# A change to a kernel

A Trainium2 kernel in raw Bass. Each change is traced through the code before it is run; then its result is given, and at the end why.

## The inputs

From the reference program:

~~~python
kernel_name = 'mk_adj_resnorm_d2_adj_r2_546a28'
_drawn_inputs = setup_inputs
def setup_inputs(seed: int=0):
    np.random.seed(seed)
    _w = jnp.asarray
    def _rec_inputs():
        import jax
        import jax.numpy as jnp
        _gk = jax.random.key(seed)
        x = -0.0004776 + 1.001 * jax.random.normal(jax.random.fold_in(_gk, 1), (1354, 512), jnp.float32)
        _a = jax.random.bernoulli(jax.random.fold_in(_gk, 2), 0.00295421, (1354, 1354))
        _a = jnp.logical_or(_a, jnp.eye(1354, dtype=bool))
        _af = _a.astype(jnp.float32)
        adj = _af
        return (x, adj)
    x, adj = _rec_inputs()
    def _L0_gnn_setup():
        import jax, jax.numpy as jnp
        import numpy as np
        N, H, E, HEADS = (1500, 512, 10000, 8)
        DK = H // HEADS
        key = jax.random.key(seed)
        k1, k2, k3, k4 = jax.random.split(key, 4)
        inst_feature = jax.random.normal(k1, (N, H), dtype=jnp.float32)
        rel_pair_index = jax.random.randint(k2, (E, 2), 0, N, dtype=jnp.int64)
        agg = jnp.zeros((N, N), dtype=jnp.float32)
        agg = agg.at[rel_pair_index[:, 0], rel_pair_index[:, 1]].set(1.0)
        agg = agg.at[jnp.arange(N), jnp.arange(N)].set(1.0)
        std = float(np.sqrt(2.0 / (H + DK)))
        Wq = jax.random.normal(k3, (H, H), dtype=jnp.float32) * std
        Wk = jax.random.normal(k4, (H, H), dtype=jnp.float32) * std
        bq = jnp.zeros((H,), dtype=jnp.float32)
        bk = jnp.zeros((H,), dtype=jnp.float32)
        return {'inst_feature': inst_feature, 'aggregator_matrix': agg, 'rel_pair_index': rel_pair_index, 'Wq': Wq, 'bq': bq, 'Wk': Wk, 'bk': bk}
    _L0_gnn_all = _L0_gnn_setup()
    _L0_gnn_in = {k: v for k, v in _L0_gnn_all.items() if k in ('rel_pair_index', 'Wq', 'bq', 'Wk', 'bk')}
    del _L0_gnn_all
    def _L1_gnn_setup():
        import jax, jax.numpy as jnp
        import numpy as np
        N = 4096
        IN_FEATURES = 512
        OUT_FEATURES = 512
        key = jax.random.key(seed)
        k_x, k_adj, k_w, k_b = jax.random.split(key, 4)
        x = jax.random.normal(k_x, (N, IN_FEATURES), dtype=jnp.float32)
        adj = jax.random.uniform(k_adj, (N, N), dtype=jnp.float32)
        stdv = 1.0 / np.sqrt(OUT_FEATURES)
        weight = jax.random.uniform(k_w, (IN_FEATURES, OUT_FEATURES), dtype=jnp.float32, minval=-stdv, maxval=stdv)
        bias = jax.random.uniform(k_b, (OUT_FEATURES,), dtype=jnp.float32, minval=-stdv, maxval=stdv)
        return {'x': x, 'adj': adj, 'weight': weight, 'bias': bias}
    _L1_gnn_all = _L1_gnn_setup()
    _L1_gnn_in = {k: v for k, v in _L1_gnn_all.items() if k in ('weight', 'bias')}
    del _L1_gnn_all
    return {'x': x, 'adj': adj, 'L0_gnn_rel_pair_index': _L0_gnn_in['rel_pair_index'], 'L0_gnn_Wq': _L0_gnn_in['Wq'], 'L0_gnn_bq': _L0_gnn_in['bq'], 'L0_gnn_Wk': _L0_gnn_in['Wk'], 'L0_gnn_bk': _L0_gnn_in['bk'], 'L1_gnn_weight': _L1_gnn_in['weight'], 'L1_gnn_bias': _L1_gnn_in['bias']}
def setup_inputs(seed=0):
    import zlib
    import numpy as np
    out = dict(_drawn_inputs(seed))
    spreads = {'L0_gnn_bq': (0.0, 2.0), 'L0_gnn_bk': (0.0, 2.0)}
    factors = {'L0_gnn_Wq': 40.394, 'L0_gnn_Wk': 46.139, 'L1_gnn_bias': 3.95}
    for name, (base, spread) in spreads.items():
        noise = np.random.default_rng([zlib.crc32(name.encode()), seed]).standard_normal(out[name].shape)
        drawn = base * np.exp(spread * noise) if base else spread * noise
        out[name] = jnp.asarray(drawn.astype(out[name].dtype))
    for name, factor in factors.items():
        out[name] = (out[name] * factor).astype(out[name].dtype)
    return out
~~~

## The kernel

This version passes the check below. Parts that the changes do not touch are left out, as marked.

~~~python
import numpy as np
import concourse.bass as bass
from concourse import mybir
from contextlib import ExitStack
N = 1354
H = 512
E = 10000
HEADS = 8
DK = H // HEADS
P = 128
T = (N + P - 1) // P
LAST = N - (T - 1) * P
NP = T * P
KF = H // P
EP = P
EC = -(-E // EP)
SLOTS = 64
TOP = 8
# ... lines 19 to 27 left out
CASTS_AFTER = {0: (4,), 1: (5,), 2: (6,), 3: (7, 8), 4: (9,), 5: (10,)}
LOOKS_IN = {8: (0, 1, 2, 3), 9: (4, 5, 6, 7)}
LOOK_AT = (0, 3, 6, 9)
# ... lines 31 to 36 stand in the diff
LAST_PARTS = ((0, 320), (320, H))
OUTS = 6
EARLY = 2
RING = 3
YS = 4
GW = H + 2
XS = 64.0
WS = 256.0
# ... lines 45 to 49 left out
FAR = 4096.0
GONE = -1e30
def resnorm_graph(nc, x, adj, pairs, pairs_left, b_qk, w1, b1, adj_t, adj_cols, wq_t, wk_t, adj_diag, out):
    f32, f16, bf16, i32 = mybir.dt.float32, mybir.dt.float16, mybir.dt.bfloat16, mybir.dt.int32
    i16, u8 = mybir.dt.int16, mybir.dt.uint8
    ALU, ACT, AX = mybir.AluOpType, mybir.ActivationFunctionType, mybir.AxisListType
    width = [P] * (T - 1) + [LAST]
    with ExitStack() as ctx:
        def sb(name, shape, dt=f32):
            return ctx.enter_context(nc.sbuf_tensor(name, shape, dt))
        def sem(name):
            return ctx.enter_context(nc.semaphore(name))
# ... lines 62 to 67 stand in the diff
        x_sb = sb("x_sb", [P, T, H])
        xs = sb("xs", [P, 2, T, H], f16)
        x1s = sb("x1s", [P, 2, T, H], f16)
        adjT = sb("adjT", [P, T, NP], f16)
# ... lines 72 to 78 stand in the diff
        whl = sb("whl", [P, 2, KF, H], f16)
        bias_col = sb("bias_col", [P, 2, KF])
        bias_q = sb("bias_q", [P, KF])
        xd = sb("xd", [P, 2, H])
        y = sb("y", [P, 2, H])
# ... lines 84 to 87 left out
        onehot = sb("onehot", [P, P * TOP], f16)
        stackL = sb("stackL", [P, NP], f16)
        bit_eye = sb("bit_eye", [P, T, WP + 1], f16)
        fold_eye = sb("fold_eye", [P, WP], f16)
# ... lines 92 to 98 stand in the diff
        below16 = sb("below16", [P, P], f16)
        slot_of = sb("slot_of", [P, P], f16)
        slot_no = sb("slot_no", [P, P, TOP], f16)
        earlier = sb("earlier", [P, SLOTS])
        col_no = sb("col_no", [P, NP], f16)
# ... lines 104 to 106 left out
        ed_i = sb("ed_i", [P, EC, 2], i32)
# ... lines 108 to 144 left out
        total = sb("total", [P, 1])
# ... lines 146 to 148 left out
        slot = sb("slot", [P, 16])
        slot_i = sb("slot_i", [P, 2], i32)
        count_i = sb("count_i", [P, 1], i32)
        raw = wraw[:, :]
        at = 0
# ... lines 154 to 159 left out
        subs16 = spread.bitcast(f16)
        spread_bf = spread.bitcast(bf16).rearrange("p (a h g) -> p a h g", a=2, h=HEADS)
        vsame16 = vsame.bitcast(f16)[:, 0:P]
        head_of = take(2)
        gsub, q, kk, dx1 = map(take, (GW, H, H, H))
        xsT, xoT, kT_slots = (take(KF * SLOTS) for _ in range(3))
        xsT, xoT = (a.bitcast(f16).rearrange("p (a n) -> p a n", a=2) for a in (xsT, xoT))
        qk = take(KF * P).rearrange("p (k two g) -> p k two g", k=KF, two=2)
        score = take(HEADS * EXTRA).rearrange("p (h g) -> p h g", h=HEADS)
# ... lines 169 to 175 stand in the diff
        d_prob, d_share = flat_stage[:, 0:N], flat_stage[:, N:2 * N]
        d_shareT = flat_stage[:, 2 * N:2 * N + NP].rearrange("p (k i) -> p k i", k=T)
        d_xT, d_qT = y[:, 0, :], y[:, 1, :]
        d_x1, d_y = xd[:, 0, :], xd[:, 1, :]
        x32 = xs[:, :, :, :].rearrange("p a t h -> p (a t h)").bitcast(f32).rearrange("p (t h) -> p t h", t=T)
        kT = x1s[:, :, :, :].rearrange("p a t h -> p (a t h)").bitcast(f32).rearrange("p (k i) -> p k i", k=KF)
# ... lines 182 to 184 left out
        tr = [ctx.enter_context(nc.psum_tensor(f"tr{i}", [P, 512], f32)) for i in range(3)]
# ... lines 186 to 188 left out
        edges_loaded, left_loaded, w1_loaded, wq_loaded, wk_loaded, bias_loaded = map(sem, ("edges_loaded", "left_loaded", "w1_loaded", "wq_loaded", "wk_loaded", "bias_loaded"))
        x_loaded = [sem(f"x_loaded{i}") for i in range(4)]
        adj_loaded = [sem(f"adj_loaded{i}") for i in range(RING)]
        diag_loaded, counts_stored, idx_ready, edges_looked_up = map(sem, ("diag_loaded", "counts_stored", "idx_ready", "edges_looked_up"))
        row_stored, col_stored, row_spread, col_spread = map(sem, ("row_stored", "col_stored", "row_spread", "col_spread"))
        y_stored = [sem(f"y_stored{i}") for i in range(YS)]
        pad_zeroed, consts, slot_consts, late_consts, bit_eye_ready = map(sem, ("pad_zeroed", "consts", "slot_consts", "late_consts", "bit_eye_ready"))
        dve_step, pool_step, edges_split = map(sem, ("dve_step", "pool_step", "edges_split"))
        x_hi, x_lo, w1_hi, w1_lo = map(sem, ("x_hi", "x_lo", "w1_hi", "w1_lo"))
        first_cast, adj_cast, words_done, words_folded, table_ready = map(sem, ("first_cast", "adj_cast", "words_done", "words_folded", "table_ready"))
        first_loaded = [sem(f"first_loaded{i}") for i in range(len(FIRST_PARTS))]
        hot_ready, looked, picked, selected = map(sem, ("hot_ready", "looked", "picked", "selected"))
        sums_done, coefs_ready = map(sem, ("sums_done", "coefs_ready"))
        y_ready, stats_ready, x1_ready, x1_hi, x1_lo = map(sem, ("y_ready", "stats_ready", "x1_ready", "x1_hi", "x1_lo"))
        mix_done, mix_hi, mix_lo, keys_ready, dots_done = map(sem, ("mix_done", "mix_hi", "mix_lo", "keys_ready", "dots_done"))
        moments_ready, root_ready, slot_moments, slot_root = map(sem, ("moments_ready", "root_ready", "slot_moments", "slot_root"))
        top_ready, top_found, flags_ready, numbered, many_ready, many_counted, onehot_ready, compacted = map(sem, ("top_ready", "top_found", "flags_ready", "numbered", "many_ready", "many_counted", "onehot_ready", "compacted"))
        count_ready = sem("count_ready")
        slot_idx_ready, xsub_in, xobj_in, gsub_in = map(sem, ("slot_idx_ready", "xsub_in", "xobj_in", "gsub_in"))
        spread_ready, subs_spread, same_ready = map(sem, ("spread_ready", "subs_spread", "same_ready"))
# ... lines 209 to 217 stand in the diff
        general_in, rows_in, general_step, early_read = map(sem, ("general_in", "rows_in", "general_step", "early_read"))
        turn = sem("turn")
        out_stored = [sem(f"out_stored{i}") for i in range(4)]
        last_stored = [sem(f"last_stored{i}") for i in range(2)]
        block = ctx.enter_context(nc.Block())
        def rows(ap2d, t):
            return ap2d[t * P:t * P + width[t], :]
        KEYS = 1
        KEY_TURNS = 5
        ROWS = KEYS + T * KEY_TURNS
        HEAD_TURNS = 4
        TAIL = 5 + HEADS * HEAD_TURNS
        ROW_TURNS = TAIL + 9
        HALVES = ROWS + T * ROW_TURNS
        MIX = HALVES + 1
        MIX_TURNS = 2
        FINISHED = MIX + KF * MIX_TURNS
# ... lines 235 to 241 stand in the diff
            for t in range(T):
                sp.dma_start(x32[0:width[t], t, :], rows(x, t)).then_inc(general_in, 16)
            sp.wait_ge(map_clear, 1)
            for t in range(T):
                sp.dma_start(rows(live_map, t), d_adj[0:width[t]]).then_inc(map_zeroed, 16)
            sp.wait_ge(map_marked, 16 * EC)
            for t in range(T):
                sp.wait_ge(turn, ROWS + t * ROW_TURNS)
                sp.dma_start(d_adj[0:width[t]], rows(adj, t)).then_inc(rows_in, 16)
                sp.dma_start(d_live[0:width[t]], rows(live_map, t)).then_inc(rows_in, 16)
            sp.wait_ge(turn, FINISHED)
        def general_pool(pool):
            pool.wait_ge(map_idx_ready, 1)
            pool.wait_ge(map_zeroed, 16 * T)
            for c in range(EC):
                nc.gpsimd.indirect_dma_start(
                    out=live_flat, out_offset=bass.IndirectOffsetOnAxis(ap=ed_idx[0:EP, c:c + 1], axis=0),
                    in_=ones[0:EP, 0:1], in_offset=None, bounds_check=N * N - 1, oob_is_err=False).then_inc(map_marked, 16)
                pool.wait_ge(map_marked, 16 * (c + 1))
            pool.wait_ge(turn, FINISHED)
        def general_pe(pe):
            mm = nc.tensor.matmul
            with pe.Fori(0, T) as t:
                at = KEYS + t * KEY_TURNS
                pe.wait_ge(turn, at + 1)
# ... lines 267 to 275 left out
            with pe.Fori(0, T) as t:
                at = ROWS + t * ROW_TURNS
# ... lines 278 to 312 left out
        def general_act(act):
            A = nc.scalar
            with act.Fori(0, T) as t:
                at = KEYS + t * KEY_TURNS
# ... lines 317 to 322 left out
            with act.Fori(0, T) as t:
                at = ROWS + t * ROW_TURNS
                act.wait_ge(turn, at + 2)
                A.copy(d_xT, tr[0][:, :]).then_inc(turn, 1)
                act.wait_ge(turn, at + 4)
# ... lines 328 to 330 left out
                for h in range(HEADS):
                    act.wait_ge(turn, at + 5 + HEAD_TURNS * h + 2)
                    A.activation(d_prob, d_score, ACT.Exp, bias=d_s[:, 4:5], accum_out=d_s[:, 7:8])
                    A.activation(d_s[:, 8:10], d_s[:, 5:7], ACT.Exp).then_inc(turn, 1)
                act.wait_ge(turn, at + TAIL + 2)
# ... lines 336 to 339 left out
                act.wait_ge(turn, at + TAIL + 5)
                A.activation(d_st[:, 10:11], d_st[:, 7:8], ACT.Sqrt, bias=eps[:]).then_inc(turn, 1)
                act.wait_ge(turn, at + TAIL + 7)
                A.activation(d_x1, d_y, ACT.Identity, bias=d_st[:, 9:10], scale=d_st[:, 8:9]).then_inc(turn, 1)
            act.wait_ge(turn, FINISHED)
        def general_dve(dve):
# ... lines 346 to 349 left out
            def step(ins):
                nonlocal k
                k += 1
                ins.then_inc(general_step, 1)
                dve.wait_ge(general_step, base + k)
# ... lines 355 to 360 stand in the diff
            V.memset(d_adj, 0.0).then_inc(map_clear, 1)
            V.memset(d_live, 0.0).then_inc(turn, 1)
            dve.wait_ge(general_in, 16 * T)
            done = k
            with dve.Fori(0, T) as t:
                at = KEYS + t * KEY_TURNS
                dve.wait_ge(turn, at)
                V.tensor_copy(d_x, x32[:, bass.ds(t, 1), :].rearrange("p o h -> p (o h)")).then_inc(turn, 1)
            s = d_s
            with dve.Fori(0, T) as t:
                base = done + t * ROW_STEPS
                k = 0
                at = ROWS + t * ROW_TURNS
                dve.wait_ge(turn, at)
# ... lines 375 to 385 left out
                for h in range(HEADS):
# ... lines 387 to 401 left out
                    if h == 0:
                        ins = V.tensor_scalar(d_share, d_prob, s[:, 14:15], None, ALU.mult)
                    else:
                        ins = V.scalar_tensor_tensor(d_share, d_prob, s[:, 14:15], d_share, ALU.mult, ALU.add)
# ... lines 406 to 429 left out
            V.memset(mix[:, :, :, N:NP], 0.0).then_inc(turn, 1)
            with dve.Fori(0, KF) as f:
                base = done + T * (ROW_STEPS + 2) + f * 3
                k = 0
                at = MIX + f * MIX_TURNS
                dve.wait_ge(turn, at + 1)
                for b, (i, j) in enumerate(SPANS):
                    high = mix[:, 0, bass.ds(f, 1), i:j].rearrange("p o i -> p (o i)")
                    low = mix[:, 1, bass.ds(f, 1), i:j].rearrange("p o i -> p (o i)")
# ... lines 439 to 444 left out
        def last_bank(half):
            return (out_bank(T - 1), tr[0])[half]
        def sum_bank(i):
            return (acc[0], acc[1], tr[2])[i % 3]
        def mix_bank(u):
# ... lines 450 to 455 stand in the diff
        def _(sp):
            sp.dma_start(ed_i[:], pairs.rearrange("(p c) two -> p c two", p=EP)).then_inc(edges_loaded, 16)
            for g, (a, b) in enumerate(FIRST_PARTS):
                sp.dma_start(stage[:, 0:2, a * P:b * P],
                             adj_t[0:2].rearrange("t p c -> p t c")[:, :, a * P:b * P]).then_inc(first_loaded[g], 16)
                if g < 3:
                    sp.dma_start(x_sb[:, a:b, :], x[a * P:b * P, :].rearrange("(t p) h -> p t h", p=P)).then_inc(x_loaded[g], 16)
            sp.dma_start(x_sb[:, T - 2, :], rows(x, T - 2)).then_inc(x_loaded[3], 16)
            sp.dma_start(x_sb[0:64, T - 1, :], x[(T - 1) * P:(T - 1) * P + 64, :]).then_inc(x_loaded[3], 16)
            sp.wait_ge(pad_zeroed, 1)
            sp.dma_start(x_sb[64:LAST, T - 1, :], x[(T - 1) * P + 64:N, :]).then_inc(x_loaded[3], 16)
            def load_adj(t):
                if t >= RING + 2:
                    sp.wait_ge(adj_cast, t - RING - 1)
# ... lines 470 to 488 left out
            sp.dma_start(bias_col[:, :, :], b_qk).then_inc(bias_loaded, 16)
            sp.wait_ge(adj_cast, T - 2)
# ... lines 491 to 498 stand in the diff
                sp.wait_ge(z_normed, n + 1)
                sp.dma_start(rows(out, t), y4(n)[0:width[t]]).then_inc(out_stored[n % 4], 16)
            sp.wait_ge(z_normed, T)
            sp.wait_ge(z_half_normed, 1)
            sp.dma_start(rows(out, OUT_ORDER[-1])[0:64, :], y4(T - 1)[0:64, :]).then_inc(last_stored[0], 16)
            for b in range(4):
                sp.wait_ge(out_stored[b], 16 * len(range(b, T - 1, 4)))
            for half in range(2):
                sp.wait_ge(last_stored[half], 16)
        @block.gpsimd
        def _(pool):
            nc.gpsimd.memset(x_sb[64:P, T - 1, :], 0.0).then_inc(pad_zeroed, 1)
# ... lines 511 to 513 left out
            nc.gpsimd.memset(ones[:], 1.0).then_inc(pool_step, 1)
# ... lines 515 to 530 left out
            nc.gpsimd.memset(earlier[:], 1.0).then_inc(late_consts, 1)
            for half in range(2):
                pool.wait_ge(late_consts, 1 + half)
                part = earlier[64 * half:64 * half + 64, :]
                nc.gpsimd.affine_select(out=part, in_=part, compare_op=ALU.is_gt, fill=0.0,
                                        base=0, pattern=[[-1, SLOTS]], channel_multiplier=1).then_inc(late_consts, 1)
            pool.wait_ge(late_consts, 3)
            nc.gpsimd.iota(col_no[:], pattern=[[1, NP]], base=0, channel_multiplier=0,
                           allow_small_or_imprecise_dtypes=True).then_inc(late_consts, 1)
            pool.wait_ge(idx_ready, 1)
            for c in range(LOOKED):
# ... lines 542 to 547 stand in the diff
                    out=found[0:EP, c:c + 1], out_offset=None, in_=adj_flat,
                    in_offset=bass.IndirectOffsetOnAxis(ap=top_i[0:EP, 3, c:c + 1], axis=0)).then_inc(top_found, 16)
            pool.wait_ge(slot_idx_ready, 1)
            nc.gpsimd.indirect_dma_start(
                out=xobj, out_offset=None, in_=x,
                in_offset=bass.IndirectOffsetOnAxis(ap=slot_i[:, 1:2], axis=0)).then_inc(xobj_in, 16)
            nc.gpsimd.indirect_dma_start(
                out=xsub, out_offset=None, in_=x,
                in_offset=bass.IndirectOffsetOnAxis(ap=slot_i[:, 0:1], axis=0)).then_inc(xsub_in, 16)
# ... lines 557 to 559 left out
            nc.gpsimd.indirect_dma_start(
                out=gsub, out_offset=None, in_=sums_dram,
                in_offset=bass.IndirectOffsetOnAxis(ap=slot_i[:, 0:1], axis=0)).then_inc(gsub_in, 16)
# ... lines 563 to 574 stand in the diff
        def _(act):
            def cast_adj(t):
                act.wait_ge(adj_loaded[t % RING], 16 * (t // RING + (t % RING == 2)))
                nc.scalar.copy(adjT[:, :, t * P:(t + 1) * P],
                               stage[:, t % RING, :].rearrange("p (k i) -> p k i", k=T)).then_inc(adj_cast, 1)
            def cast_first(g):
                a, b = FIRST_PARTS[g]
                act.wait_ge(first_loaded[g], 16)
                nc.scalar.copy(adjT[:, a:b, 0:2 * P].rearrange("p k (t i) -> p t k i", t=2),
# ... lines 584 to 586 left out
            def high_x(g):
                act.wait_ge(x_loaded[g], 16 if g < 3 else 48)
                for t in range(*FIRST_PARTS[g]):
                    nc.scalar.mul(xs[:, 0, t, :], x_sb[:, t, :], XS).then_inc(x_hi, 1)
# ... lines 591 to 595 left out
            for k in range(T):
                nc.scalar.mul(bit_eye[:, k, 0:WP], fold_eye[:], WORD_ONE * 2 ** k).then_inc(bit_eye_ready, 1)
# ... lines 598 to 602 left out
            for i in range(T):
# ... lines 604 to 606 left out
                act.dma_start(sums_dram[i * P:(i + 1) * P, 0:H], y4(i)).then_inc(y_stored[i % YS], 16)
                for t in CASTS_AFTER.get(i, ()):
                    cast_adj(t)
                if i == T - 1:
                    act.dma_start(sums_dram.rearrange("(t p) c -> p t c", p=P)[:, :, H:GW], counts[:, :, :]).then_inc(counts_stored, 16)
                if i == T - 2:
                    act.wait_ge(picked, LOOKS)
                    act.wait_ge(wq_loaded, 16)
                    nc.scalar.mul(wqk_hi[0], wT[:, 0], WQS).then_inc(wqk_hi_ready, 1)
                act.wait_ge(stats_ready, i + 1)
                nc.scalar.activation(x_sb[:, i, :], y4(i), ACT.Identity, bias=st[:, i % 2, 9:10],
                                     scale=st[:, i % 2, 8:9]).then_inc(x1_ready, 1)
                act.wait_ge(x1_ready, i + 1)
                nc.scalar.mul(x1s[:, 0, i, :], x_sb[:, i, :], XS).then_inc(x1_hi, 1)
            def mix_high(u):
                i, j = SPANS[u // KF]
                act.wait_ge(mix_done, u + 1)
                nc.scalar.mul(mix[:, 0, u % KF, i:j], mix_bank(u)[:, 0:j - i], 1.0 / XS).then_inc(mix_hi, 1)
# ... lines 625 to 627 left out
            nc.scalar.mul(wqk_hi[1], wT[:, 1], WQS).then_inc(wqk_hi_ready, 1)
            act.wait_ge(bias_row_loaded, 16)
            nc.scalar.mul(bias_hl[:, 0], bias_row[:, :], WS).then_inc(bias_split, 1)
            for u in range(3):
                mix_high(u)
# ... lines 633 to 639 stand in the diff
            nc.scalar.mul(xoT[:, 0], tr[2][:, 0:KF * SLOTS], XS).then_inc(xoT_hi, 1)
            act.wait_ge(xsub_T, 1)
            nc.scalar.mul(xsT[:, 0], tr[1][:, 0:KF * SLOTS], XS).then_inc(xsT_hi, 1)
            nc.scalar.mul(xo16[:, 0], xobj, XS).then_inc(xo_hi, 1)
            act.wait_ge(k_done, 1)
            act.wait_ge(bias_loaded, 16)
            for k in range(KF):
                last = nc.scalar.activation(kT_slots[:, k * SLOTS:(k + 1) * SLOTS], tr[2][:, k * SLOTS:(k + 1) * SLOTS],
                                            ACT.Identity, bias=bias_col[:, 1, k:k + 1], scale=1.0 / (XS * WQS))
# ... lines 649 to 658 left out
            mix_high(7)
            act.wait_ge(slot_moments, 2)
            root(st[:, 1], eps[:]).then_inc(slot_root, 1)
# ... lines 662 to 672 stand in the diff
                general_act(act)
            for t in range(T):
                act.wait_ge(z_moments, t + 1)
                root(st[:, t % 2], eps[:]).then_inc(z_root, 1)
                act.wait_ge(z_stats, t + 1)
                part = y4(t) if t < T - 1 else y4(t)[:, 0:HALF]
                nc.scalar.activation(part, part, ACT.Identity, bias=st[:, t % 2, 9:10],
                                     scale=st[:, t % 2, 8:9]).then_inc(z_normed, 1)
            act.wait_ge(z_normed, T)
            act.wait_ge(z_half_normed, 1)
            act.dma_start(rows(out, OUT_ORDER[-1])[64:P, :], y4(T - 1)[64:P, :]).then_inc(last_stored[1], 16)
        @block.vector
        def _(dve):
            steps = 0
            def step(ins):
                nonlocal steps
                steps += 1
                ins.then_inc(dve_step, 1)
                dve.wait_ge(dve_step, steps)
# ... lines 692 to 728 left out
            def fold(i):
                bank, new = tr[i % 2], fold_in[:, i % 2, :]
# ... lines 731 to 756 left out
            def pick(n):
                dve.wait_ge(looked, n + 1)
                dve.wait_ge(col_spread, 16)
                part, bank = edge_slice(n), tr[n % 2]
# ... lines 761 to 767 left out
            fits = slot[:, 8:9]
# ... lines 769 to 899 left out
            V.tensor_tensor(onehot[0:EP].rearrange("p (f c) -> p f c", f=P), pos16[0:EP].unsqueeze(1).broadcast_to([EP, P, TOP]),
                            slot_no[0:EP], ALU.is_equal).then_inc(onehot_ready, 1)
            many_candidates()
            dve.wait_ge(compacted, 1)
            step(V.tensor_copy(slot[:, 0:3], acc[3][:, CMP:CMP + 3]))
            V.tensor_copy(slot_i[:], slot[:, 0:2]).then_inc(slot_idx_ready, 1)
            sub, col, valid = slot[:, 3:4], slot[:, 1:2], slot[:, 2:3]
            step(V.tensor_scalar(slot[:, 5:6], valid, -1.0, FAR, ALU.add, ALU.mult))
            step(V.tensor_tensor(sub, slot[:, 0:1], slot[:, 5:6], ALU.add))
            eye = ident[0:64, 0:64]
            step(V.tensor_scalar(subs16[0:64, 0:64], eye, sub[0:64], None, ALU.mult))
            step(V.tensor_scalar(subs16[0:64, 64:128], eye, sub[0:64], None, ALU.mult))
            V.tensor_scalar(subs16[0:64, 128:192], eye, col[0:64], None, ALU.mult).then_inc(spread_ready, 1)
# ... lines 913 to 924 stand in the diff
            dve.wait_ge(same_ready, 1)
            dup_row, dup_key, rep, keep = small[:, 0:1], small[:, 1:2], small[:, 2:3], small[:, 3:4]
            junk = small[:, 16:80]
            step(V.tensor_tensor_reduce(out=junk, in0=same[:, 0:SLOTS], in1=earlier[:], scale=1.0, scalar=0.0,
                                        op0=ALU.mult, op1=ALU.max, accum_out=dup_row))
            step(V.tensor_tensor_reduce(out=junk, in0=keq, in1=earlier[:], scale=1.0, scalar=0.0,
                                        op0=ALU.mult, op1=ALU.max, accum_out=dup_key))
# ... lines 932 to 940 stand in the diff
            V.scalar_tensor_tensor(xsT[:, 1], tr[1][:, 0:KF * SLOTS], XS, xsT[:, 0], ALU.mult, ALU.subtract).then_inc(xsT_ready, 1)
            dve.wait_ge(w1_hi, 1)
            V.scalar_tensor_tensor(whl[:, 1], w1_raw, WS, whl[:, 0], ALU.mult, ALU.subtract).then_inc(w1_lo, 1)
            dve.wait_ge(xo_hi, 1)
            V.scalar_tensor_tensor(xo16[0:64, 1], xobj[0:64], XS, xo16[0:64, 0], ALU.mult, ALU.subtract).then_inc(xo_lo, 1)
            dve.wait_ge(q_done, 1)
            dve.wait_ge(keys_ready, 1)
            dve.wait_ge(biased, 16)
            for k in range(KF):
                last = V.scalar_tensor_tensor(qk[:, k], tr[1][:, k * SLOTS:(k + 1) * SLOTS].unsqueeze(1).broadcast_to([P, 2, SLOTS]),
                                              bias_q[:, k:k + 1],
                                              kT_slots[:, k * SLOTS:(k + 1) * SLOTS].unsqueeze(1).broadcast_to([P, 2, SLOTS]),
                                              ALU.add, ALU.mult)
# ... lines 954 to 956 left out
            gone = slot[:, 6:7]
# ... lines 958 to 961 left out
            high, middle, low = (score_part[:, n] for n in range(3))
# ... lines 963 to 966 left out
            V.tensor_tensor(low[0:64], rest[0:64], middle[0:64], ALU.subtract).then_inc(dve_step, 1)
# ... lines 968 to 970 left out
            V.tensor_tensor(spread_bf[:, 0], eye_bf[:, :].unsqueeze(1).broadcast_to([P, HEADS, SLOTS]),
                            high.unsqueeze(2).broadcast_to([P, HEADS, SLOTS]), ALU.mult).then_inc(scores_ready, 1)
            V.tensor_tensor(spread_bf[0:64, 1], eye_bf[0:64].unsqueeze(1).broadcast_to([64, HEADS, SLOTS]),
                            low[0:64].unsqueeze(2).broadcast_to([64, HEADS, SLOTS]), ALU.mult).then_inc(scores_ready, 1)
# ... lines 975 to 1000 left out
            norm_a, norm_b = st[:, 0], st[:, 1]
# ... lines 1002 to 1017 left out
            V.scalar_tensor_tensor(vsame16[64:P], same[64:P], vv[64:P], vsame16[64:P], ALU.mult, ALU.subtract).then_inc(shares_ready, 1)
# ... lines 1019 to 1024 left out
            step(V.scalar_tensor_tensor(q, gsub[:, 0:H], n[:, 2:3], q, ALU.mult, ALU.add))
            mix_low(6)
            dve.wait_ge(mixed, 1)
            step(V.scalar_tensor_tensor(q, tr[2][:, :], 1.0 / (XS * VS), q, ALU.mult, ALU.add))
            moments(norm_b, q).then_inc(slot_moments, 1)
            mix_low(7)
            dve.wait_ge(slot_root, 1)
            step(scale_shift(norm_a))
# ... lines 1033 to 1050 stand in the diff
                general_dve(dve)
            def finish_stats(t):
                dve.wait_ge(z_root, t + 1)
# ... lines 1054 to 1059 stand in the diff
                dve.wait_ge(z_ready, t + 1)
                if t >= 2:
                    dve.wait_ge(z_normed, t - 1)
# ... lines 1063 to 1067 left out
            for n, (a, b) in enumerate(LAST_PARTS):
                part = y4(t)[:, a:b]
                dve.wait_ge(out_done, T + n)
# ... lines 1071 to 1073 left out
                ins = V.bn_stats(last_st[:, 6 * n:6 * n + 6], part)
                if n == 0:
                    ins.then_inc(dve_step, 1)
# ... lines 1077 to 1083 left out
            part = y4(t)[:, HALF:H]
            V.tensor_scalar(part, part, st[:, t % 2, 8:9], st[:, t % 2, 9:10], ALU.mult, ALU.add).then_inc(z_half_normed, 1)
        @block.tensor
        def _(pe):
            mm = nc.tensor.matmul
# ... lines 1089 to 1107 left out
            def look(n):
                part = edge_slice(n)
# ... lines 1110 to 1151 left out
            def mix_rows(first, last):
                for u, k in MIX_ORDER[first:last]:
                    i, j = SPANS[u // KF]
                    f = u % KF
                    if k == 0 and 2 <= u < 4:
                        pe.wait_ge(y_ready, T - 3 + u)
                    elif k == 0 and u >= 4:
# ... lines 1159 to 1169 stand in the diff
            mm(acc[3][:, TOT:TOT + TOP], ones16[0:EP, :], flag[0:EP, :], start=True, stop=True).then_inc(numbered, 1)
            mix_rows(31, 37)
            pe.wait_ge(onehot_ready, 1)
            for c in range(TOP):
                last = mm(acc[3][:, CMP:CMP + 3], onehot[0:EP, c:P * TOP:TOP], top3[0:EP, c, :], start=(c == 0), stop=(c == TOP - 1))
            last.then_inc(compacted, 1)
            pe.wait_ge(many_ready, 1)
            mm(tr[1][:, 0:1], ones16[0:EP, :], many16[0:EP, :], start=True, stop=True).then_inc(many_counted, 1)
            mix_rows(37, 42)
            pe.wait_ge(spread_ready, 1)
            mm(tr[0][:, 0:192], ones16[0:64, :], subs16[0:64, 0:192], start=True, stop=True).then_inc(subs_spread, 1)
# ... lines 1181 to 1213 left out
            mm(tr[1][:, :], ones_bf[0:64, :], spread_bf[0:64, 1].rearrange("p h g -> p (h g)"), start=False, stop=True).then_inc(scores_spread, 1)
            mm(tr[2][:, HEADS:HEADS + 1], same[0:64, :], small[0:64, 3:4], start=True, stop=True).then_inc(live_done, 1)
# ... lines 1216 to 1218 left out
            mm(tr[2][:, :], vsame16, xo16[:, 0], start=True, stop=False)
            mm(tr[2][:, :], vsame16[0:64, :], xo16[0:64, 1], start=False, stop=True).then_inc(mixed, 1)
            mix_rows(88, 117)
            pe.wait_ge(change_ready, 1)
            for k in range(KF):
# ... lines 1224 to 1234 stand in the diff
            def weigh(bank, n, columns):
                t = OUT_ORDER[n]
                for k in range(KF):
                    for m, (a, b) in enumerate(((0, 0), (0, 1), (1, 0))):
                        last = mm(bank, mix[:, a, k, t * P:(t + 1) * P], whl[:, b, k, columns], start=(k == 0 and m == 0), stop=False)
                return last
            for n in range(EARLY):
                last = weigh(out_bank(n)[:, :], n, slice(0, H))
            last.then_inc(early_read, 1)
            with overflow(pe):
                for n in range(EARLY):
                    mm(out_bank(n)[:, :], ones16[:], whl[:, 0, 0, :], start=False, stop=True)
                general_pe(pe)
                for n in range(EARLY):
                    weigh(out_bank(n)[:, :], n, slice(0, H))
# ... lines 1250 to 1263 stand in the diff
                if n >= OUTS:
                    pe.wait_ge(z_ready, n - OUTS + 1)
                else:
                    pe.wait_ge(mix_lo, (4, 4, 9, 10, 11, 12)[n])
                if n < T - 1:
                    weigh(out_bank(n)[:, :], n, slice(0, H))
                    correct(out_bank(n)[:, :], n, slice(0, H))
            for n, (a, b) in enumerate(LAST_PARTS):
# ... lines 1272 to 1307 left out
~~~

## The check

Each version is built for the chip and then run in the instruction-level simulator with its race detector on. The run must end, and the outputs must be finite and agree with the reference within bounds. A version can fail by a data race, a semaphore race, a deadlock, NaN or inf, wrong values, a read of memory that it has not written, or a refusal by the build. The simulator fills memory that was never written with NaN and refuses most reads of bytes that still belong to an earlier tile.

## Change 1, to the kernel above

~~~diff
--- before.py
+++ after.py
@@ -31,6 +31,11 @@
 MIX_ORDER = [(u, k) for k in range(T - 1) for u in range(2)] + [(u, T - 1) for u in range(2)] + [(u, k) for u in range(2, 12) for k in range(T)]
 OUT_ORDER = (*range(5), T - 1, *range(5, T - 1))
 BIAS_ROW = SLOTS - 1
+EVEN = 64
+ODD = LAST - EVEN
+CAP = BIAS_ROW - ODD
+BACK_PARTS = ((0, 1), (1, 5), (T - 1, T), (5, T - 1))
+BACK_BEFORE = {0: 0, 1: 1, 5: 2, 6: 3}
 SPANS = [(0, 512), (512, 1024), (1024, N)]
 UNITS = KF * len(SPANS)
 HALF = H // 2
@@ -62,6 +67,7 @@
         row_dram = nc.dram_tensor("row_dram", [LEFT * EP], f16, kind="Internal").ap()
         col_dram = nc.dram_tensor("col_dram", [LEFT * EP], u8, kind="Internal").ap()
         sums_dram = nc.dram_tensor("sums_dram", [NP, GW], f32, kind="Internal").ap()
+        x1_dram = nc.dram_tensor("x1_dram", [N, H], f32, kind="Internal").ap()
         live_map = nc.dram_tensor("live_map", [N, N], f32, kind="Internal").ap()
         live_flat = live_map.rearrange("i (j o) -> (i j) o", o=1)
         adj_flat = adj.rearrange("i (j o) -> (i j) o", o=1)
@@ -72,7 +78,7 @@
         stage = sb("stage", [P, RING, NP])
         flat_stage = stage[:, :, :].rearrange("p r n -> p (r n)")
         w1_raw = flat_stage[:, 0:KF * H].rearrange("p (k o) -> p k o", k=KF)
-        col_rows = flat_stage[0:BIAS_ROW, KF * H:KF * H + N]
+        col_rows = flat_stage[:, KF * H:KF * H + N]
         counts = sb("counts", [P, T, 2])
         wraw = sb("wraw", [P, 3 * KF * H])
         wT = sb("wT", [P, 2, KF, H])
@@ -92,7 +98,12 @@
         folded = sb("folded", [P, WP], i32)
         fold_in = sb("fold_in", [P, 2, WP], i32)
         table = sb("table", [P, P], f16)
-        stackR = sb("stackR", [P, 2, H], f16)
+        stackR = sb("stackR", [P, H], f16)
+        adj_tail = sb("adj_tail", [P, NP], f16)
+        free = KF * H + N
+        x1_odd = flat_stage[0:SLOTS, free:free + H]
+        x1_tail = flat_stage[:, free + H:free + H + H // 2].bitcast(f16)
+        back_i = sb("back_i", [SLOTS, 1], i32)
         ident = sb("ident", [P, P])
         ones = sb("ones", [P, P])
         ones16 = sb("ones16", [P, P], f16)
@@ -169,7 +180,7 @@
         assert at <= 3 * KF * H
         bias_row = raw[0:1, 3 * KF * H - 2 * H:3 * KF * H - H]
         bias_hl = raw[0:1, 3 * KF * H - H:3 * KF * H].bitcast(f16).rearrange("p (a h) -> p a h", a=2)
-        dT = onehot[:, 0:2 * KF * SLOTS].rearrange("p (a n) -> p a n", a=2)
+        dT = onehot[:, :].rearrange("p (a k two s) -> p a k two s", a=2, k=KF, two=2)
         mix = xs[:, :, :, :].rearrange("p a t h -> p (a t h)").rearrange("p (a k i) -> p a k i", a=2, k=KF)
         d_adj, d_live, d_mask, d_score = (raw[:, n * N:(n + 1) * N] for n in range(4))
         d_x = raw[:, 4 * N:4 * N + H]
@@ -209,9 +220,12 @@
         xsub_T, xobj_T, xsT_ready, xoT_ready, q_done, k_done = map(sem, ("xsub_T", "xobj_T", "xsT_ready", "xoT_ready", "q_done", "k_done"))
         xsT_hi, xoT_hi, xo_hi, xo_lo, wqk_hi_ready, wqk_lo_ready = map(sem, ("xsT_hi", "xoT_hi", "xo_hi", "xo_lo", "wqk_hi_ready", "wqk_lo_ready"))
         cols_in, cols_laid, scores_ready, scores_spread = map(sem, ("cols_in", "cols_laid", "scores_ready", "scores_spread"))
+        tail_laid, odd_zeroed, odd_in, odd_laid = map(sem, ("tail_laid", "odd_zeroed", "odd_in", "odd_laid"))
+        x1_stored, back_ready, row_ready, x1_scattered = map(sem, ("x1_stored", "back_ready", "row_ready", "x1_scattered"))
+        x1_back = [sem(f"x1_back{i}") for i in range(len(BACK_PARTS))]
         live_done, exps_in, exps_done, shares_ready, mixed = map(sem, ("live_done", "exps_in", "exps_done", "shares_ready", "mixed"))
         qk_read, change_ready, change_T, dT_hi, dT_lo = map(sem, ("qk_read", "change_ready", "change_T", "dT_hi", "dT_lo"))
-        dS_done, right_hi, right_lo, low_ready = map(sem, ("dS_done", "right_hi", "right_lo", "low_ready"))
+        dS_done, right_hi, right_lo = map(sem, ("dS_done", "right_hi", "right_lo"))
         bias_row_loaded, bias_split, biased, ones_laid, out_done, z_ready, z_moments, z_root = map(sem, ("bias_row_loaded", "bias_split", "biased", "ones_laid", "out_done", "z_ready", "z_moments", "z_root"))
         z_stats, z_normed, z_half_normed = map(sem, ("z_stats", "z_normed", "z_half_normed"))
         map_clear, map_idx_ready, map_zeroed, map_marked = map(sem, ("map_clear", "map_idx_ready", "map_zeroed", "map_marked"))
@@ -235,7 +249,7 @@
         ROW_STEPS = 8 + HEADS * 11 + 3 + 3
         def overflow(eng):
             eng.wait_ge(count_ready, 1)
-            return eng.If(eng.value_load(count_i[0:1, 0:1], min_val=0, max_val=E) > SLOTS)
+            return eng.If(eng.value_load(count_i[0:1, 0:1], min_val=0, max_val=E) > CAP)
         def general_sp(sp):
             sp.wait_ge(turn, KEYS)
             sp.wait_ge(early_read, 1)
@@ -355,6 +369,8 @@
             dve.wait_ge(counts_stored, 16)
             for b in range(YS):
                 dve.wait_ge(y_stored[b], 16 * len(range(b, T, YS)))
+            for part in x1_back:
+                dve.wait_ge(part, 16)
             step(V.tensor_scalar(pos_all, ed_ok[0:EP], -float(N * N), float(N * N), ALU.mult, ALU.add))
             step(V.tensor_tensor(pos_all, pos_all, ed_lin[0:EP], ALU.add))
             V.tensor_copy(ed_idx[0:EP], pos_all).then_inc(map_idx_ready, 1)
@@ -450,6 +466,8 @@
             return acc[(2, 4, 0, 1)[u % 4]]
         def y4(t):
             return (y if t % 4 < 2 else xd)[:, t % 2, :]
+        def twice(bank):
+            return bank[:, 0:KF * SLOTS].rearrange("p (k s) -> p k s", k=KF).unsqueeze(2).broadcast_to([P, KF, 2, SLOTS])
         def edge_slice(n):
             return slice(n * EB * EP, min((n + 1) * EB, LEFT) * EP)
         @block.sync
@@ -491,8 +509,30 @@
             sp.dma_start(w1_raw, w1.rearrange("(k p) o -> p k o", p=P)).then_inc(w1_loaded, 16)
             sp.dma_start(wT[:, 0], wq_t.rearrange("(k p) o -> p k o", p=P)).then_inc(wq_loaded, 16)
             sp.dma_start(wT[:, 1], wk_t.rearrange("(k p) o -> p k o", p=P)).then_inc(wk_loaded, 16)
+            for half in range(2):
+                sp.dma_start(adj_tail[EVEN * half:EVEN * half + EVEN, 0:N], adjT[0:EVEN, T - 1, 0:N]).then_inc(tail_laid, 16)
+            for t in range(T):
+                sp.wait_ge(x1_ready, t + 1)
+                sp.dma_start(rows(x1_dram, t), x_sb[0:width[t], t, :]).then_inc(x1_stored, 16)
+            sp.wait_ge(x1_hi, T)
+            sp.dma_start(x1_tail[0:EVEN, :], x1s[0:EVEN, 0, T - 1, :]).then_inc(tail_laid, 16)
+            sp.wait_ge(x1_lo, T)
+            sp.dma_start(x1_tail[EVEN:P, :], x1s[0:EVEN, 1, T - 1, :]).then_inc(tail_laid, 16)
+            sp.wait_ge(odd_zeroed, 1)
+            sp.dma_start(x1_odd[CAP:BIAS_ROW, :], x_sb[EVEN:LAST, T - 1, :]).then_inc(odd_in, 16)
+            sp.wait_ge(ones_laid, 1)
+            for half in range(2):
+                sp.dma_start(stackL[SLOTS * half + CAP:SLOTS * half + BIAS_ROW, 0:N], adjT[EVEN:LAST, T - 1, 0:N]).then_inc(odd_laid, 16)
             sp.wait_ge(bias_split, 2)
-            sp.dma_start(stackR[BIAS_ROW:BIAS_ROW + 1, :, :], bias_hl[:, :, :]).then_inc(biased, 16)
+            for half in range(2):
+                at = SLOTS * half + BIAS_ROW
+                sp.dma_start(stackR[at:at + 1, :], bias_hl[:, half, :]).then_inc(biased, 16)
+            sp.wait_ge(x1_scattered, 16)
+            for n, (a, b) in enumerate(BACK_PARTS):
+                if b < T:
+                    sp.dma_start(x_sb[:, a:b, :], x1_dram[a * P:b * P, :].rearrange("(t p) h -> p t h", p=P)).then_inc(x1_back[n], 16)
+                else:
+                    sp.dma_start(x_sb[0:LAST, a, :], rows(x1_dram, a)).then_inc(x1_back[n], 16)
             with overflow(sp):
                 general_sp(sp)
             for n, t in enumerate(OUT_ORDER[:-1]):
@@ -542,6 +582,8 @@
                 nc.gpsimd.indirect_dma_start(
                     out=ed_adj[0:EP, c:c + 1], out_offset=None, in_=adj_flat,
                     in_offset=bass.IndirectOffsetOnAxis(ap=ed_idx[0:EP, c:c + 1], axis=0)).then_inc(edges_looked_up, 16)
+            pool.wait_ge(adj_cast, T - 2)
+            nc.gpsimd.memset(x1_odd, 0.0).then_inc(odd_zeroed, 1)
             pool.wait_ge(top_ready, 1)
             for c in range(TOP):
                 nc.gpsimd.indirect_dma_start(
@@ -563,12 +605,20 @@
             pool.wait_ge(adj_cast, T - 2)
             nc.gpsimd.indirect_dma_start(
                 out=col_rows, out_offset=None, in_=adj_cols,
-                in_offset=bass.IndirectOffsetOnAxis(ap=slot_i[0:BIAS_ROW, 0:1], axis=0)).then_inc(cols_in, 16)
+                in_offset=bass.IndirectOffsetOnAxis(ap=slot_i[:, 0:1], axis=0)).then_inc(cols_in, 16)
             pool.wait_ge(ones_laid, 1)
             for rows_in in (cols_in, xsub_in, xobj_in, gsub_in):
                 pool.wait_ge(rows_in, 16)
-            nc.gpsimd.tensor_copy(stackL[0:BIAS_ROW, 0:N], col_rows).then_inc(cols_laid, 1)
-            pool.wait_ge(cols_laid, 1)
+            nc.gpsimd.tensor_copy(stackL[0:CAP, 0:N], col_rows[0:CAP]).then_inc(cols_laid, 1)
+            nc.gpsimd.tensor_copy(stackL[SLOTS:SLOTS + CAP, 0:N], col_rows[SLOTS:SLOTS + CAP]).then_inc(cols_laid, 1)
+            pool.wait_ge(cols_laid, 2)
+            pool.wait_ge(back_ready, 1)
+            pool.wait_ge(row_ready, 1)
+            pool.wait_ge(x1_stored, 16 * T)
+            nc.gpsimd.indirect_dma_start(
+                out=x1_dram, out_offset=bass.IndirectOffsetOnAxis(ap=back_i[:, 0:1], axis=0),
+                in_=q[0:SLOTS, :], in_offset=None, bounds_check=N - 1, oob_is_err=False).then_inc(x1_scattered, 16)
+            pool.wait_ge(x1_scattered, 16)
             with overflow(pool):
                 general_pool(pool)
         @block.scalar
@@ -633,7 +683,7 @@
             act.wait_ge(w1_loaded, 16)
             nc.scalar.mul(whl[:, 0], w1_raw, WS).then_inc(w1_hi, 1)
             act.wait_ge(late_consts, 4)
-            nc.scalar.activation(stackL[0:64, :], col_no[0:64, :], ACT.Identity, bias=ones[0:64, 0:1], scale=0.0).then_inc(ones_laid, 1)
+            nc.scalar.activation(stackL[:, :], col_no[:, :], ACT.Identity, bias=ones[:, 0:1], scale=0.0).then_inc(ones_laid, 1)
             mix_high(3)
             act.wait_ge(xobj_in, 16)
             act.wait_ge(xobj_T, 1)
@@ -662,11 +712,10 @@
             mix_high(8)
             mix_high(9)
             act.wait_ge(change_T, 1)
-            nc.scalar.mul(dT[:, 0, :], tr[0][:, 0:KF * SLOTS], XS).then_inc(dT_hi, 1)
-            act.wait_ge(change_ready, 1)
-            nc.scalar.mul(stackR[64:P, 0, :], dx1[64:P, :], WS).then_inc(right_hi, 1)
+            nc.scalar.mul(dT[:, 0], twice(tr[0]), XS).then_inc(dT_hi, 1)
             act.wait_ge(dS_done, 1)
-            nc.scalar.mul(stackR[0:BIAS_ROW, 0, :], tr[2][0:BIAS_ROW, :], 1.0 / XS).then_inc(right_hi, 1)
+            for at in (SLOTS, 0):
+                nc.scalar.mul(stackR[at:at + BIAS_ROW, :], tr[2][at:at + BIAS_ROW, :], 1.0 / XS).then_inc(right_hi, 1)
             mix_high(10)
             mix_high(11)
             with overflow(act):
@@ -913,12 +962,11 @@
             dve.wait_ge(many_counted, 1)
             step(V.scalar_tensor_tensor(total[:], tr[1][:, 0:1], 2.0 * SLOTS, seen[:, TOP - 1:TOP], ALU.mult, ALU.add))
             V.tensor_scalar(count_i[:], total[:], float(E), None, ALU.min).then_inc(count_ready, 1)
-            step(V.tensor_scalar(fits, total[:], float(SLOTS), None, ALU.is_le))
-            dve.wait_ge(late_consts, 4)
-            V.tensor_scalar(stackL[64:P, :], col_no[64:P, :], sub[64:P], None, ALU.is_equal).then_inc(low_ready, 1)
+            step(V.tensor_scalar(fits, total[:], float(CAP), None, ALU.is_le))
             mix_low(2)
             V.tensor_scalar(head_of[:, 0:1], row_no[:, 0:1], float(DK), None, ALU.is_lt)
             V.tensor_scalar(head_of[:, 1:2], row_no[:, 0:1], float(DK), None, ALU.is_ge)
+            dve.wait_ge(late_consts, 4)
             dve.wait_ge(subs_spread, 1)
             step(V.tensor_scalar(same, tr[0][:, 0:P], sub, None, ALU.is_equal))
             V.scalar_tensor_tensor(keq, tr[0][:, P:P + SLOTS], col, same[:, 0:SLOTS], ALU.is_equal, ALU.mult).then_inc(same_ready, 1)
@@ -932,9 +980,13 @@
             step(V.scalar_tensor_tensor(rep, dup_row, 0.0, valid, ALU.is_equal, ALU.mult))
             step(V.tensor_tensor(rep, rep, fits, ALU.mult))
             step(V.scalar_tensor_tensor(keep, dup_key, 0.0, valid, ALU.is_equal, ALU.mult))
+            step(V.tensor_scalar(slot[0:SLOTS, 10:11], rep[0:SLOTS], -FAR, FAR, ALU.mult, ALU.add))
+            V.tensor_tensor(back_i[:, :], slot[0:SLOTS, 10:11], slot[0:SLOTS, 0:1], ALU.add).then_inc(back_ready, 1)
             dve.wait_ge(bias_split, 1)
             V.scalar_tensor_tensor(bias_hl[:, 1], bias_row[:, :], WS, bias_hl[:, 0], ALU.mult, ALU.subtract).then_inc(bias_split, 1)
             mix_low(3)
+            dve.wait_ge(odd_in, 16)
+            step(V.tensor_scalar(x1_odd, x1_odd, fits[0:SLOTS], None, ALU.mult))
             dve.wait_ge(xoT_hi, 1)
             V.scalar_tensor_tensor(xoT[:, 1], tr[2][:, 0:KF * SLOTS], XS, xoT[:, 0], ALU.mult, ALU.subtract).then_inc(xoT_ready, 1)
             dve.wait_ge(xsT_hi, 1)
@@ -1033,18 +1085,19 @@
             step(V.tensor_scalar(kk, kk, norm_a[:, 8:9], norm_a[:, 9:10], ALU.mult, ALU.add))
             dve.wait_ge(slot_root, 2)
             step(scale_shift(norm_b))
-            step(V.tensor_scalar(q, q, norm_b[:, 8:9], norm_b[:, 9:10], ALU.mult, ALU.add))
-            step(V.tensor_tensor(dx1, q, kk, ALU.subtract))
-            V.tensor_scalar(dx1, dx1, rep, None, ALU.mult).then_inc(change_ready, 1)
+            V.tensor_scalar(q, q, norm_b[:, 8:9], norm_b[:, 9:10], ALU.mult, ALU.add).then_inc(row_ready, 1)
+            dve.wait_ge(row_ready, 1)
+            step(V.tensor_tensor(dx1[0:SLOTS], q[0:SLOTS], kk[0:SLOTS], ALU.subtract))
+            V.scalar_tensor_tensor(dx1[0:SLOTS], dx1[0:SLOTS], rep[0:SLOTS], x1_odd, ALU.mult, ALU.add).then_inc(change_ready, 1)
             mix_low(8)
             mix_low(9)
             dve.wait_ge(dT_hi, 1)
-            V.scalar_tensor_tensor(dT[:, 1, :], tr[0][:, 0:KF * SLOTS], XS, dT[:, 0, :], ALU.mult, ALU.subtract).then_inc(dT_lo, 1)
+            for two in range(2):
+                V.scalar_tensor_tensor(dT[:, 1, :, two], tr[0][:, 0:KF * SLOTS].rearrange("p (k s) -> p k s", k=KF), XS, dT[:, 0, :, two],
+                                       ALU.mult, ALU.subtract).then_inc(dT_lo, 1)
             dve.wait_ge(right_hi, 1)
-            V.scalar_tensor_tensor(stackR[64:P, 1, :], dx1[64:P, :], WS, stackR[64:P, 0, :], ALU.mult, ALU.subtract).then_inc(right_lo, 1)
-            dve.wait_ge(right_hi, 2)
-            V.scalar_tensor_tensor(stackR[0:BIAS_ROW, 1, :], tr[2][0:BIAS_ROW, :], 1.0 / XS, stackR[0:BIAS_ROW, 0, :],
-                                   ALU.mult, ALU.subtract).then_inc(right_lo, 1)
+            low = slice(SLOTS, SLOTS + BIAS_ROW)
+            V.scalar_tensor_tensor(stackR[low, :], tr[2][low, :], 1.0 / XS, stackR[low, :], ALU.mult, ALU.subtract).then_inc(right_lo, 1)
             mix_low(10)
             mix_low(11)
             with overflow(dve):
@@ -1054,6 +1107,8 @@
                 scale_shift(st[:, t % 2]).then_inc(z_stats, 1)
             for t in range(T - 1):
                 dve.wait_ge(out_done, t + 1)
+                if t in BACK_BEFORE:
+                    dve.wait_ge(x1_back[BACK_BEFORE[t]], 16)
                 if t >= 4:
                     dve.wait_ge(out_stored[t % 4], 16 * (t // 4))
                 V.scalar_tensor_tensor(y4(t), out_bank(t)[:, :], 1.0 / WS, x_sb[:, OUT_ORDER[t], :], ALU.mult, ALU.add).then_inc(z_ready, 1)
@@ -1159,11 +1214,14 @@
                         pe.wait_ge(mix_lo, u - 3)
                     if u == 0:
                         pe.wait_ge(x1_lo, k + 1)
-                    for half in range(2):
-                        ins = mm(mix_bank(u)[:, 0:j - i], x1s[0:width[k], half, k, f * P:(f + 1) * P], adjT[0:width[k], k, i:j],
-                                 start=(k == 0 and half == 0), stop=(k == T - 1 and half == 1))
-                    if k == T - 1:
-                        ins.then_inc(mix_done, 1)
+                    if k < T - 1:
+                        for half in range(2):
+                            mm(mix_bank(u)[:, 0:j - i], x1s[:, half, k, f * P:(f + 1) * P], adjT[:, k, i:j],
+                               start=(k == 0 and half == 0), stop=False)
+                    else:
+                        pe.wait_ge(tail_laid, 16 * 4)
+                        mm(mix_bank(u)[:, 0:j - i], x1_tail[:, f * P:(f + 1) * P], adj_tail[:, i:j],
+                           start=False, stop=True).then_inc(mix_done, 1)
             mix_rows(0, 31)
             pe.wait_ge(flags_ready, 1)
             mm(acc[3][:, PRE:PRE + TOP], below16[0:EP, :], flag[0:EP, :], start=True, stop=True)
@@ -1224,11 +1282,11 @@
                 last = nc.tensor.transpose(tr[0][:, k * SLOTS:(k + 1) * SLOTS], dx1[0:64, k * P:(k + 1) * P], ident[0:64, 0:64])
             last.then_inc(change_T, 1)
             mix_rows(117, 122)
-            pe.wait_ge(dT_lo, 1)
+            pe.wait_ge(dT_lo, 2)
             pe.wait_ge(w1_lo, 1)
             for k in range(KF):
                 for n, (a, b) in enumerate(((0, 0), (0, 1), (1, 0))):
-                    last = mm(tr[2][0:64, :], dT[:, a, k * SLOTS:(k + 1) * SLOTS], whl[:, b, k, :],
+                    last = mm(tr[2][:, :], dT[:, a, k].rearrange("p two s -> p (two s)"), whl[:, b, k, :],
                               start=(k == 0 and n == 0), stop=(k == KF - 1 and n == 2))
             last.then_inc(dS_done, 1)
             mix_rows(122, UNITS * T)
@@ -1250,14 +1308,12 @@
             def correct(bank, n, columns):
                 t = OUT_ORDER[n]
                 if n == 0:
-                    pe.wait_ge(cols_laid, 1)
-                    pe.wait_ge(low_ready, 1)
+                    pe.wait_ge(cols_laid, 2)
+                    pe.wait_ge(odd_laid, 16 * 2)
                     pe.wait_ge(right_hi, 2)
-                    pe.wait_ge(right_lo, 2)
-                    pe.wait_ge(biased, 16)
-                for half in range(2):
-                    last = mm(bank, stackL[:, t * P:(t + 1) * P], stackR[:, half, columns], start=False, stop=(half == 1))
-                last.then_inc(out_done, 1)
+                    pe.wait_ge(right_lo, 1)
+                    pe.wait_ge(biased, 16 * 2)
+                mm(bank, stackL[:, t * P:(t + 1) * P], stackR[:, columns], start=False, stop=True).then_inc(out_done, 1)
             for n in range(EARLY):
                 correct(out_bank(n)[:, :], n, slice(0, H))
             for n in range(EARLY, T):
~~~

### Trace

1. The hunks, in order.
 - Constants: EVEN=64, ODD=74-64=10, CAP=63-10=53, and the reload parts.
 - New DRAM `x1_dram`. `col_rows` goes to 128 partitions. `stackR` becomes [P,H]. New `adj_tail` and `back_i`. `x1_odd` and `x1_tail` are views in `stage`.
 - `dT` is widened to [P,2,4,2,64].
 - New semaphores, and `low_ready` goes. The overflow threshold becomes CAP, and general DVE waits for `x1_back`.
 - SP: tail copies, `x1_dram` stores, odd rows, two bias DMAs, and the reload of `x_sb`.
 - Pool: memset of `x1_odd`, a 128-row gather, two copies into `stackL`, and a scatter of `q`.
 - ACT: `stackL` filled on all partitions, doubled `dT`, and `stackR` in two halves.
 - DVE: `fits` at CAP, `back_i`, odd rows scaled, `dx1` on 64 rows, and the low half of `stackR`.
 - PE: the last k tile is one matmul, the dS product has 128 rows, and `correct` is one matmul.

2. Do the stage views fit and stay apart? `w1_raw` covers words 0:2048, `col_rows` 2048:3402, `x1_odd` 3402:3914 and `x1_tail` 3914:4170, of 3*1408=4224. They are disjoint. The memset waits `adj_cast` for T-2=9. Casts 2 to 10 are nine, so the ring has been read. `onehot` holds 1024 f16 and `dT` needs 2*4*2*64=1024.

3. Is the packed last tile correct? `x1_tail` holds the high half of rows 0:64 on partitions 0:64 and the low half on 64:128. `adj_tail` repeats adjacency rows 0:64 in both halves. Four DMAs raise `tail_laid` to 64, and PE waits `16 * 4`, the whole total. Spans end at N, so the unwritten columns N:NP of `adj_tail` are never read. This product is right.

4. Where do the ten dropped rows go? `x1_odd[53:63]` takes `x_sb[64:74]` after `odd_zeroed`. DVE waits `odd_in` 16 and multiplies by `fits`. The final `dx1` adds it, so `stackR[53:63]` carries those rows times W1. `stackL[53:63]` and `[117:127]` get adjacency rows 64:74. PE waits `odd_laid` 32, the total. With total<=53, slots 53 to 62 are not valid, so `rep` is 0 there. The values agree.

5. Does the scatter skip unchanged slots? With `rep`=0, `back_i` = 4096+row, above the bound of 1353. With `rep`=1 it is the row itself. Pool waits `back_ready`, `row_ready` and all 176 of `x1_stored`. SP reloads only after `x1_scattered`. Output 0 uses part 0, outputs 1 to 4 part 1, output 5 (tile 10) part 2, and outputs 6 to 10 (tiles 5 to 9) part 3. `BACK_BEFORE` matches, and each part has its own semaphore.

6. Can `x_sb` be overwritten while an older reader runs? Stores are complete by `x1_stored`, and the splits by `x1_hi` and `x1_lo`. The odd-row read is complete by `odd_in`, which DVE waits before it produces `row_ready`. That chain reaches SP through Pool.

7. Could the new SP waits close a cycle? SP goes `x1_ready`, `x1_hi`, `x1_lo`, `odd_zeroed`, `ones_laid`, `bias_split`. PE needs `tail_laid`, issued after `x1_lo` 11, which its own u=0 path wants anyway. ACT reaches `ones_laid` after three `mix_high` calls, which need PE and `tail_laid`, both earlier than SP's `ones_laid` wait. DVE gives the second `bias_split` before it waits `odd_in`. Pool's memset needs cast 9, done at i=5. No cycle appears in the printed lines.

8. Is the dS evacuation legal? ACT reads `tr[2][64:127]`, increments, then reads `tr[2][0:63]`. DVE after `right_hi` 1 reads `tr[2][64:127]`. The two can overlap in one bank, but on quadrants 0 and 1 against 2 and 3. The Trainium skill's PSUM page says different quadrants of a bank may be accessed together. Starts at 64 with 63 partitions stay within the upper half. `right_hi` 1 can only be the upper half, as ScalarE's queue is strict FIFO. `dT_lo` is waited at 2, its total.

9. Who waits on the bias rows? Before, one DMA raised `biased` by 16. Now SP issues, for half 0 and then half 1, `sp.dma_start(stackR[at:at + 1, :], bias_hl[:, half, :]).then_inc(biased, 16)`, with nothing between them. The total is 32. PE was changed to `pe.wait_ge(biased, 16 * 2)`. DVE has a second waiter that no hunk touches: `dve.wait_ge(biased, 16)`, just before the `qk` writes.

10. Does 16 still mean one definite event? Both DMAs are in flight together. The Trainium skill's DMA page says completion is not FIFO per issuing engine, and that with two DMAs sharing a semaphore a partial count may be filled by increments of both. So DVE's 16 can be met by half 0, by half 1 or by a mixture. Does any other wait cover it? DVE waits `q_done` and `keys_ready`, from PE and ACT. The printed part of neither path waits on `biased` before that point, and PE's 32 comes only in `correct`. Nothing printed orders the second increment against this wait.

11. Does it protect real bytes? `bias_hl` is the last 512 words of partition 0 in `raw`, and `qk` and `score` are taken late from the same buffer. The `take` calls before `spread` are left out, so the overlap cannot be summed here. A wait on a DMA that reads `bias_hl`, placed right before writes to `qk`, likely guards writes to `qk` or `score`, since DVE reads nothing of `stackR` there. If `qk` and `bias_hl` overlap, the half-1 read of `bias_hl` also races the `qk` write. The ambiguity of the wait itself needs no overlap.

12. Remaining places. `stackL` is filled by ACT before Pool and SP write it, both behind `ones_laid`, on disjoint partitions. `stackR` rows 63 and 127 are outside `at:at + BIAS_ROW`. The doubled slots rest on `slot_i` holding the same slots in the upper half, which the old use of `sub[64:P]` with `dx1[64:P]` needed too. SBUF grows by 2816-1024 bytes and a few more, and the total cannot be formed.

13. Weighing: arithmetic, reload order and shapes hold. The one defect is the old `biased` wait of 16 against two unordered increments of 16. It is met before any output. The forecast is a semaphore race, with a data race on `bias_hl` as its close second. A pass is possible if the two DMAs on one queue are counted as ordered and the bytes do not overlap.

Verdict before the run: it fails with a semaphore race (chance of passing: 24 in 100).

### Result

The version failed with a semaphore race.

~~~text
SemaphoreRace: DVE (I-1734) waits for semaphore $225 biased >= 16, which can be met by SP (I-128) (incremented it to 16) and also by SP (I-129) (incremented it to 32): on hardware the wait may pass after either.
~~~

## Trying a fix

Steps 9 and 10 found it: DVE's untouched `dve.wait_ge(biased, 16)` meets two increments, SP I-128 to 16 and I-129 to 32 on semaphore $225. The repair must wait for the total of 32, as PE already does, so both `bias_hl` reads precede the `qk` writes.

~~~diff
--- before.py
+++ after.py
@@ -998,5 +998,5 @@
             dve.wait_ge(q_done, 1)
             dve.wait_ge(keys_ready, 1)
-            dve.wait_ge(biased, 16)
+            dve.wait_ge(biased, 16 * 2)
             for k in range(KF):
                 last = V.scalar_tensor_tensor(qk[:, k], tr[1][:, k * SLOTS:(k + 1) * SLOTS].unsqueeze(1).broadcast_to([P, 2, SLOTS]),
~~~

At 32 both bias DMAs have landed, whichever finished first, so the wait has one meaning. SP issues the second directly after the first, so no new cycle arises. The printed totals of `tail_laid`, `odd_laid`, `x1_stored` and `dT_lo` are all waited in full, and `right_hi` comes from one in-order engine. The remaining risk is a second fault hidden by this one, such as the two engines reading `tr[2]` or an alias in left-out lines. A pass is likely. Chance of passing: 84 in 100.

The patched version passed the check.

The run confirms that `biased` at 32 gives DVE's wait one meaning, and that no second fault shows in the simulator; the patched version was not run on a chip. The patch cures the fault: both copies have landed before the `qk` writes. It gives up only the overlap of the later copy with those writes and keeps the whole change. The printed lines show no other place to mend.

## Why change 1 failed

The message is one case of a rule for any wait for at least a count, where the increments are of equal size: an increment that the wait does not count is safe only when it is ordered after the wait, or after the increments that the wait does count. Here the other copy's increment is ordered after neither. Before the change a single copy raised the semaphore, so its 16 was exact.

On a chip the wait can pass early. Whether data suffers depends on whether writes after it, to `qk` or `score`, overlap `bias_hl`. All three are cut from `raw`, but some of the `take` lines are left out, so harm is possible yet not shown, and not run.

The trace in hindsight. The forecast was right, and steps 9 and 10, which decided it, hold. Recounted: T=11, LAST=74, CAP=53, stage words to 4170 of 4224, 176 for `x1_stored`, 64 for `tail_laid`, 32 for `odd_laid`. Step 11's overlap of `bias_hl` with `qk` rested on left-out `take` lines and stays open; the patched version, which waits for both copies, does not have that race. Step 7 spoke only of printed lines, and step 12 could not form the SBUF total; the patched version, equal but for one wait, settles that the build fits, that no deadlock occurs in the simulator, and that the values agree within the check's bounds.

To carry over. When a change adds an increment to a semaphore, as when one DMA is split into several, list every engine's wait on that semaphore, including waiters in blocks that the change does not touch. For each wait, check that every increment it does not count is ordered after the wait or after the increments that it counts; where one is not, wait for the total that includes it.
